# A change to a kernel

A Trainium2 kernel in raw Bass. Each change is traced through the code before it is run; then its result is given, and at the end why.

## The inputs

From the reference program:

~~~python
kernel_name = 'mk_dlrm_tower_d1_rec_r8_a25f33'
~~~

The reference program's inputs, by name, type and shape:

~~~text
dense_ctx: float32 [512, 16]
ids: int32 [512, 32]
tbl_0: float32 [125000, 64]
tbl_1: float32 [125000, 64]
tbl_2: float32 [125000, 64]
tbl_3: float32 [1250, 64]
tbl_4: float32 [1000, 64]
tbl_5: float32 [12500, 64]
tbl_6: float32 [12500, 64]
tbl_7: float32 [12500, 64]
tbl_8: float32 [1250, 64]
tbl_9: float32 [1250, 64]
tbl_10: float32 [1000, 64]
tbl_11: float32 [1250, 64]
tbl_12: float32 [1250, 64]
tbl_13: float32 [1000, 64]
tbl_14: float32 [1250, 64]
tbl_15: float32 [1250, 64]
tbl_16: float32 [1000, 64]
tbl_17: float32 [1250, 64]
tbl_18: float32 [1250, 64]
tbl_19: float32 [1000, 64]
tbl_20: float32 [1250, 64]
tbl_21: float32 [1250, 64]
tbl_22: float32 [1250, 64]
tbl_23: float32 [1250, 64]
tbl_24: float32 [1250, 64]
tbl_25: float32 [12500, 64]
tbl_26: float32 [1250, 64]
tbl_27: float32 [12500, 64]
tbl_28: float32 [12500, 64]
tbl_29: float32 [1250, 64]
tbl_30: float32 [12500, 64]
tbl_31: float32 [1250, 64]
W_top1: float32 [272, 512]
b_top1: float32 [512]
W_top2: float32 [512, 256]
b_top2: float32 [256]
W_top3: float32 [256, 1]
L0_rec_W0: float32 [128, 1024]
L0_rec_b0: float32 [128]
L0_rec_W1: float32 [128, 4096]
L0_rec_b1: float32 [128]
~~~

## The kernel

This version passes the check below. Lines that stand in the diff are not repeated here, as marked.

~~~python
import concourse.bass as bass
from concourse import mybir
from contextlib import ExitStack
import numpy as np
B = 512
M = 32
D = 64
O = 128
HALF = M // 2
SHIFTS = 4
LAST = 4
PAIRS = SHIFTS * HALF + LAST
GRAM = HALF // 2
COLS = PAIRS + GRAM + 1
VCOLS = PAIRS + 1
# ... lines 16 to 24 stand in the diff
DENSE = 16
BANK = 512
W1_PARTS = (0, 2, 8, 16, 24, 32)
def build(nc, table, ids, base, w1t, w0p, w0x, w0g, cin_b, top1, top1d, top2, top3, b_top, dense, out):
    F32, I32 = mybir.dt.float32, mybir.dt.int32
    ALU, ACT = mybir.AluOpType, mybir.ActivationFunctionType
    with ExitStack() as ctx:
        def sb(name, cols, dt=F32):
            return ctx.enter_context(nc.sbuf_tensor(name, [128, cols], dt))
        def sem(name):
            return ctx.enter_context(nc.semaphore(name))
# ... lines 36 to 45 stand in the diff
        w0p_sb = sb("w0p_sb", 4 * VCOLS)
# ... lines 47 to 56 stand in the diff
        top1_at, top1d_at = 0, 2 * TOP1
        top2_at = top1d_at + 128
        dense_at = top2_at + 4 * TOP2
        z_at = dense_at + B
        hid1, hid2 = prod[0:2], prod[2]
        psum = ctx.enter_context(nc.psum_tensor("psum", [128, 8 * BANK], F32))
        def bank(n, col=0, cols=BANK, part=0, parts=128):
            return psum[part:part + parts, n * BANK + col:n * BANK + col + cols]
        XT = 0
# ... lines 66 to 71 stand in the diff
        W_BANKS = (ACC, ACC + 1, SPARE)
        ids_in_sb = sem("ids_in_sb")
        w0p_in_sb, w0x_in_sb = sem("w0p_in_sb"), sem("w0x_in_sb")
        w1_in_sb = [sem(f"w1_in_sb{n}") for n in range(len(W1_PARTS) - 1)]
        small_in_sb = sem("small_in_sb")
        top_in_sb = sem("top_in_sb")
# ... lines 78 to 84 stand in the diff
        prod_ready = sem("prod_ready")
        fills_ready = sem("fills_ready")
        w0_ready = sem("w0_ready")
# ... lines 88 to 102 stand in the diff
        stored = sem("stored")
        W_PARTS = [(16, 17, 19, 21), (21, 22, 24, 26), (26, 28, 30, 32)]
        TOP_DMAS = 3 + 2 * TOP1 // 128
        W_ROWS = 10
        V_GROUPS = -(-VCOLS // 4)
        COPIER = [n % 3 // 2 for n in range(V_GROUPS)]
        def wait(eng, s, n):
            if n > 0:
                eng.wait_ge(s, n)
        block = ctx.enter_context(nc.Block())
        @block.sync
        def _(sp):
            sp.dma_start(at(t_sb, ids_in, [[1, idx.shape[1]]]).bitcast(I32), ids).then_inc(ids_in_sb, 16)
            sp.dma_start(at(t_sb, pair_in, [[1, 2 * 4 * VCOLS]]), w0p).then_inc(w0p_in_sb, 16)
            for n, (x0, x1) in enumerate(zip(W1_PARTS, W1_PARTS[1:])):
                sp.dma_start(w1_sb[:, x0 * O:x1 * O], w1t[:, x0 * O:x1 * O]).then_inc(w1_in_sb[n], 16)
            sp.dma_start(cin_bias[:, 0:2], cin_b).then_inc(small_in_sb, 16)
            sp.dma_start(top_bias[:, :], b_top).then_inc(small_in_sb, 16)
            sp.wait_ge(u_done, 2 * M)
            sp.dma_start(w0g_sb[:, :], w0g).then_inc(w0g_in_sb, 16)
            sp.dma_start(w1_sb[:, top1_at:top1_at + 2 * TOP1], top1).then_inc(top_in_sb, 16)
            sp.dma_start(w1_sb[:, top2_at:top2_at + 4 * TOP2], top2).then_inc(top_in_sb, 16)
            sp.dma_start(top3_sb[:, :], top3).then_inc(top_in_sb, 16)
            for j in range(TOP1 // 128):
                sp.dma_start(w1_sb[32 * j:32 * j + DENSE, top1d_at:top1d_at + 128], top1d[:, 128 * j:128 * (j + 1)])\
                    .then_inc(top_in_sb, 16)
                sp.dma_start(w1_sb[32 * j:32 * j + DENSE, dense_at:dense_at + B], dense).then_inc(top_in_sb, 16)
            sp.wait_ge(l3_ready, 2)
            row = prod[3][:, :].ap[0][0]
# ... lines 132 to 143 stand in the diff
                c = (s * TILES + 2 * t) * D
# ... lines 145 to 152 stand in the diff
                pe.wait_ge(prod_ready, 2 * u + g + 1)
            for n in range(2):
                wait(pe, t_copied[n], copied(n, 4 * u + v - 1))
            for n in range(2):
                for p in range(2):
                    j = 4 * (v % 2) + 2 * p + n
                    x, y = (SUB // 2 * g + j) * 2 * M + HALF, 4 * j * COLS
# ... lines 160 to 204 stand in the diff
            for e in range(2):
                if part in (None, e):
                    last = dve.tensor_tensor(at(p, e * COLS, [[2 * COLS, SUB], [HALF, SHIFTS], [1, HALF]]),
                                             at(x, x0, [[M, SUB], [0, SHIFTS], [1, HALF]]),
                                             at(x, x0 + SHIFTS * e, [[M, SUB], [1, SHIFTS], [1, HALF]]), ALU.mult)
            if part in (None, 2):
                last = dve.tensor_tensor(at(p, SHIFTS * HALF, [[2 * COLS, SUB], [COLS, 2], [1, LAST]]),
                                         at(x, x0, [[M, SUB], [LAST, 2], [1, LAST]]),
                                         at(x, x0 + HALF // 2, [[M, SUB], [LAST, 2], [1, LAST]]), ALU.mult)
                last.then_inc(prod_ready, 1)
            return last
        def weight_products(pe, x):
            if x in W1_PARTS:
                pe.wait_ge(w1_in_sb[W1_PARTS.index(x)], 16)
            k, y = divmod(x, HALF)
            w = w1_sb[:, x * O:(x + 1) * O]
            if x == 0:
                pe.wait_ge(w0_ready, 1)
            wait(pe, u_cross, x - 1)
            pe.matmul(bank(W_BANKS[2 * x % 3], 0, 4 * VCOLS), w, w0p_sb[:, :], start=True, stop=True)\
                .then_inc(u_done, 1)
            c = (2 * k * HALF + y) * HALF
            if x == 0:
                pe.wait_ge(w0_ready, 2)
            wait(pe, u_pairs, x)
            pe.matmul(bank(W_BANKS[(2 * x + 1) % 3], 0, HALF * HALF), w, w0x_sb[:, c:c + HALF * HALF],
                      start=True, stop=True).then_inc(u_done, 1)
        def copy_pairs(act, x):
            act.wait_ge(u_done, 2 * x + 1)
            src = at(psum, W_BANKS[2 * x % 3] * BANK, [[VCOLS, 4], [1, VCOLS]])
            act.activation(at(t_sb, coef_t_at + x, [[M, 4], [128, VCOLS]]), src, ACT.Copy).then_inc(u_pairs, 1)
        def copy_cross(dve, x):
            dve.wait_ge(u_done, 2 * x + 2)
            dve.tensor_copy(cross[:, x * HALF * HALF:(x + 1) * HALF * HALF],
                            bank(W_BANKS[(2 * x + 1) % 3], 0, HALF * HALF)).then_inc(u_cross, 1)
        XS, KS = HALF * HALF, HALF ** 3
        def add_cross(eng, e, i, k, dims, src, src_dims):
            dst = coef_t_at + i * 128 + 2 * M * e + HALF + HALF * k
            return eng.tensor_tensor(at(t_sb, dst, dims), at(t_sb, dst, dims), at(cross, src, src_dims), ALU.add)
        def fold_first(eng, shifts, step):
            for e in range(2):
                mine = [s for s in shifts if s // SHIFTS == e]
                for k in range(2 if mine else 0):
                    last = add_cross(eng, e, mine[0] % SHIFTS * HALF, k,
                                     [[HALF * 128, len(mine)], [128, HALF], [1, HALF]],
                                     k * KS + mine[0] * HALF, [[HALF, len(mine)], [XS, HALF], [1, HALF]])
            for e in range(2 if 0 in shifts else 0):
                last = add_cross(eng, e, SHIFTS * HALF, 0, [[HALF, 2], [128, LAST], [1, HALF]],
                                 LAST * e * XS + HALF // 2 * HALF, [[KS, 2], [XS, LAST], [1, HALF]])
            last.then_inc(step, 1)
        def fold_second(eng, shifts, step):
            for s in shifts:
                e, i = divmod(s, SHIFTS)
                for h, n in ((0, HALF - s), (HALF - s, s)) if s else ():
                    last = add_cross(eng, e, i * HALF + h, 0, [[HALF, 2], [128, n], [1, HALF]],
                                     (h + s) % HALF * XS + (HALF - s) * HALF, [[KS, 2], [XS, n], [1, HALF]])
            for e in range(2 if 0 in shifts else 0):
                last = add_cross(eng, e, SHIFTS * HALF, 0, [[HALF, 2], [128, LAST], [1, HALF]],
                                 (HALF // 2 + LAST * e) * XS + HALF // 2 * HALF, [[KS, 2], [XS, LAST], [1, HALF]])
            last.then_inc(step, 1)
        def transpose_coef(pe, n):
            if n < HALF and n % 4 == 0:
                pe.wait_ge(fold_step, 2 + n // 4)
            if n >= 4:
                pe.wait_ge(coef_ready[COPIER[n - 4]], COPIER[:n - 3].count(COPIER[n - 4]))
            for i in range(4 * n, min(4 * n + 4, VCOLS)):
# ... lines 271 to 309 stand in the diff
            pool.wait_ge(ident_zero, 1)
# ... lines 311 to 320 stand in the diff
                    pool.indirect_dma_start(rows[:, c:c + D], None, table[:, :],
                                            bass.IndirectOffsetOnAxis(ap=idx[:, g:g + 1], axis=0))\
                        .then_inc(gathered[s], 16)
        @block.tensor
        def _(pe):
            pe.wait_ge(ident_ready, 1)
            for n in range(10):
                pe.matmul(bank(TG, 0, 128), ident[:, :], ident[:, :], start=True, stop=True)
# ... lines 329 to 382 stand in the diff
                                     start=False, stop=(n == 1))
                    if n == 1:
                        last.then_inc(l1_done, 1)
            for j in range(TOP2 // 128):
                for n in range(TOP1 // 128):
                    if j == 0:
                        pe.wait_ge(l1_ready, n + 1)
                    c = top2_at + n * TOP2 + 128 * j
                    last = pe.matmul(bank(ACC + j), w1_sb[:, c:c + 128],
                                     hid1[n // 2][:, n % 2 * B:(n % 2 + 1) * B], start=(n == 0), stop=(n == 3))
                last.then_inc(l2_done, 1)
            for n in range(TOP2 // 128):
                pe.wait_ge(l2_ready, n + 1)
                for j in range(4):
                    c = n * B + j * B // 4
                    last = pe.matmul(bank(L3, 0, B // 4, 32 * j, 1), top3_sb[:, n:n + 1],
                                     hid2[:, c:c + B // 4], start=(n == 0), stop=(n == 1), tile_position=(0, 32 * j))
            last.then_inc(l3_done, 1)
        @block.scalar
        def _(act):
            def pairs(start, end):
                for x in range(start, end):
# ... lines 405 to 462 stand in the diff
                               bias=top_bias[:, j:j + 1]).then_inc(l1_ready, 1)
            for j in range(TOP2 // 128):
                act.wait_ge(l2_done, j + 1)
                act.activation(hid2[:, j * B:(j + 1) * B], bank(ACC + j), ACT.Relu,
                               bias=top_bias[:, 4 + j:5 + j]).then_inc(l2_ready, 1)
            act.wait_ge(l3_done, 1)
            for j in range(2):
                last = act.activation(at(prod[3], 0, [[1, B // 4]], 32 * j, 1), bank(L3, 0, B // 4, 32 * j, 1), ACT.Copy)
            last.then_inc(l3_ready, 1)
        @block.vector
        def _(dve):
            dve.wait_ge(ids_in_sb, 32)
            n = idx.shape[1]
            dve.tensor_tensor(idx[:, :], at(t_sb, ids_in, [[1, n]]).bitcast(I32),
                              at(t_sb, base_in, [[1, n]]).bitcast(I32), ALU.add).then_inc(idx_ready, 1)
            dve.wait_ge(w0p_in_sb, 16)
            n = 4 * VCOLS
            dve.tensor_tensor(w0p_sb[:, :], t_sb[:, pair_in:pair_in + n], t_sb[:, pair_in + n:pair_in + 2 * n],
                              ALU.add).then_inc(w0_ready, 1)
            dve.wait_ge(w0x_in_sb, 16)
            n = HALF * HALF
            dve.tensor_tensor(at(w0x_sb, 0, [[2 * n, 2], [n, 2], [1, n]]), at(t_sb, cross_in, [[n, 2], [0, 2], [1, n]]),
                              at(t_sb, cross_in + 2 * n, [[n, 2], [0, 2], [1, n]]), ALU.add).then_inc(w0_ready, 1)
            def cross_copies(start, end):
                for x in range(start, end):
                    copy_cross(dve, x)
            for n in range(8):
                cross_copies(n, n + 1)
                last = dve.memset(at(prod[n // 2], COLS * (1 + SUB * (n % 2)) - 1, [[COLS, SUB]]), 1.0)
            last.then_inc(fills_ready, 1)
# ... lines 493 to 513 stand in the diff
            dve.wait_ge(fold_step, 1)
            for i in range(SHIFTS):
# ... lines 516 to 533 stand in the diff
            last.then_inc(l3_ready, 1)
def _pairs():
    out = np.zeros((2, 2, PAIRS, 2), np.int64)
    for e in range(2):
        for k in range(2):
            at = [(h, (h + s) % HALF) for s in range(SHIFTS * e, SHIFTS * (e + 1)) for h in range(HALF)]
            at += [(h, h + HALF // 2) for h in range(LAST * e, LAST * (e + 1))]
            out[e, k] = np.array(at) + HALF * k
    return out.reshape(4, PAIRS, 2)
def kernel(**inputs):
    import concourse.bacc as bacc
    from concourse import mybir as _mybir
    from concourse.bass_utils import run_bass_kernel_spmd
# ... lines 547 to 553 stand in the diff
    pairs = _pairs()
    w0p = np.zeros((O, 2, 4, VCOLS), w0.dtype)
    w0p[:, 0, :, :PAIRS] = w0[:, pairs[..., 0], pairs[..., 1]]
    other = pairs[..., 0] != pairs[..., 1]
    w0p[:, 1, :, :PAIRS][:, other] = w0[:, pairs[..., 1], pairs[..., 0]][:, other]
    w0p[:, 0, 0, PAIRS] = a["L0_rec_b0"]
    lo, hi = slice(0, HALF), slice(HALF, M)
    w0x = np.stack([w0[:, lo, hi], w0[:, hi, lo], w0[:, hi, lo].transpose(0, 2, 1), w0[:, lo, hi].transpose(0, 2, 1)], axis=1)
    w0g = w0.reshape(O, M, 2, 2, GRAM).transpose(3, 2, 1, 4, 0).reshape(128, GRAM * O)
    arrays = {
        "table": np.concatenate(tables, axis=0),
        "ids": ids,
        "base": base,
        "w1t": w1.transpose(2, 1, 0).reshape(O, M * O),
        "w0p": w0p.reshape(O, -1),
        "w0x": w0x.reshape(O, -1),
        "w0g": w0g,
        "cin_b": np.stack([a["L0_rec_b0"], a["L0_rec_b1"]], axis=1),
        "top1": a["W_top1"][:2 * O].reshape(2, O, TOP1).transpose(1, 0, 2).reshape(O, -1),
        "top1d": a["W_top1"][2 * O:],
        "top2": a["W_top2"].reshape(4, 128, TOP2).transpose(1, 0, 2).reshape(128, -1),
        "top3": a["W_top3"].reshape(2, 128).T,
        "b_top": np.concatenate([a["b_top1"].reshape(4, 128), a["b_top2"].reshape(2, 128)], axis=0).T,
        "dense": a["dense_ctx"].T,
    }
    arrays = {name: np.ascontiguousarray(x) for name, x in arrays.items()}
    nc = bacc.Bacc("TRN2", target_bir_lowering=False, num_devices=1)
    args = [nc.dram_tensor(name, x.shape, _mybir.dt.from_np(x.dtype), kind="ExternalInput").ap()
            for name, x in arrays.items()]
    out = nc.dram_tensor("out", (4, B // 4), _mybir.dt.float32, kind="ExternalOutput").ap()
    build(nc, *args, out)
    r = run_bass_kernel_spmd(nc, [arrays], core_ids=[0])
    return r.results[0]["out"].reshape(B, 1)
~~~

## The check

Each version is built for the chip and then run in the instruction-level simulator with its race detector on. The run must end, and the outputs must be finite and agree with the reference within bounds. A version can fail by a data race, a semaphore race, a deadlock, NaN or inf, wrong values, a read of memory that it has not written, or a refusal by the build. The simulator fills memory that was never written with NaN and refuses most reads of bytes that still belong to an earlier tile.

## Change 1, to the kernel above

~~~diff
--- before.py
+++ after.py
@@ -16,9 +16,10 @@
 UNIT = 32
 SUB = UNIT // 2
 GROUP = 8
-UNITS = 4
-CHUNK = UNIT * UNITS
-CHUNKS = B // CHUNK
+UNITS = B // UNIT
+SLOTS = 8
+ROW_SLOTS = 4
+AHEAD = 4
 PER_GATHER = 128 // M
 TILES = UNIT // PER_GATHER
 TOP1, TOP2 = 512, 256
@@ -36,10 +37,10 @@
         def at(t, col, dims, part=0, parts=128):
             row = t[:, :].ap[0][0]
             return bass.AP(t[:, :].tensor, part * row + col, [[row, parts]] + dims)
-        t_sb = sb("t_sb", 2 * COLS * CHUNK)
+        t_sb = sb("t_sb", SLOTS * COLS * UNIT)
         coef = sb("coef", VCOLS * O)
-        coef_t_at = COLS * CHUNK
-        rows = sb("rows", UNITS * TILES * D)
+        coef_t_at = SLOTS // 2 * COLS * UNIT
+        rows = sb("rows", ROW_SLOTS * TILES * D)
         prod = [sb(f"prod{n}", SUB // 2 * 4 * COLS) for n in range(4)]
         xx = [sb(f"xx{n}", SUB * 2 * M) for n in range(2)]
         w1_sb = sb("w1_sb", M * O)
@@ -47,10 +48,12 @@
         w0x_sb = sb("w0x_sb", 2 * 2 * HALF * HALF)
         w0g_sb = w0x_sb
         ident = sb("ident", 128)
+        fold4 = sb("fold4", 3 * UNIT)
+        acc_sb = [sb(f"acc_sb{n}", 2 * O) for n in range(2)]
         cin_bias = sb("cin_bias", 4)
         top_bias = sb("top_bias", 6)
         top3_sb = sb("top3_sb", 2)
-        idx = sb("idx", UNITS * CHUNKS * TILES, I32)
+        idx = sb("idx", UNITS * TILES, I32)
         cross = coef
         pair_in, cross_in, base_in = 0, 2 * 4 * VCOLS, 2 * 4 * VCOLS + 4 * HALF * HALF
         ids_in = base_in + idx.shape[1]
@@ -66,6 +69,7 @@
         SPARE = 1
         TG = 2
         ACC = 6
+        Z = SPARE
         L1 = XT
         L3 = TG + 2
         C_BANKS = (ACC, ACC + 1, SPARE, TG)
@@ -78,7 +82,7 @@
         w0g_in_sb = sem("w0g_in_sb")
         idx_ready = sem("idx_ready")
         ident_zero, ident_ready = sem("ident_zero"), sem("ident_ready")
-        gathered = [sem(f"gathered{s}") for s in range(UNITS)]
+        gathered = [sem(f"gathered{s}") for s in range(ROW_SLOTS)]
         xt_done = sem("xt_done")
         xx_ready = sem("xx_ready")
         gram_ready = sem("gram_ready")
@@ -88,15 +92,16 @@
         bias_ready = sem("bias_ready")
         t_done = sem("t_done")
         t_copied = [sem(f"t_copied{p}") for p in range(2)]
-        cin1_done = sem("cin1_done")
-        t_free = sem("t_free")
+        cin_done = sem("cin_done")
+        acc_copied = sem("acc_copied")
+        z_done, z_copied = sem("z_done"), sem("z_copied")
+        fold4_step, fold4_ready = sem("fold4_step"), sem("fold4_ready")
         u_done = sem("u_done")
         u_pairs = sem("u_pairs")
         u_cross = sem("u_cross")
         fold_step = sem("fold_step")
         coef_tr = sem("coef_tr")
         coef_ready = [sem(f"coef_ready{n}") for n in range(2)]
-        acc_free = sem("acc_free")
         l1_done, l1_ready = sem("l1_done"), sem("l1_ready")
         l2_done, l2_ready = sem("l2_done"), sem("l2_ready")
         l3_done, l3_ready = sem("l3_done"), sem("l3_ready")
@@ -132,12 +137,12 @@
             sp.dma_start(out, bass.AP(prod[3][:, :].tensor, 0, [[32 * row, 4], [1, B // 4]])).then_inc(stored, 16)
             sp.wait_ge(stored, 16)
         def copier(group, p):
-            return int(p == 1 and group % 2 == 1 and group // 4 != UNITS - 1)
+            return int(p == 1 and group % 2 == 1 and group // 4 != AHEAD - 1)
         def copied(n, groups):
             return sum(copier(i, p) == n for i in range(groups) for p in range(2))
-        def transpose_rows(pe, q, s):
-            u = UNITS * q + s
-            pe.wait_ge(gathered[s], (q + 1) * 16 * TILES)
+        def transpose_rows(pe, u):
+            s = u % ROW_SLOTS
+            pe.wait_ge(gathered[s], (u // ROW_SLOTS + 1) * 16 * TILES)
             wait(pe, xx_ready, 2 * u)
             wait(pe, gram_ready, 2 * u)
             for t in range(TILES // 2):
@@ -145,8 +150,7 @@
                 last = pe.matmul(bank(XT, 128 * t, 128), rows[:, c:c + 2 * D], ident[:, :],
                                  is_transpose=True, start=True, stop=True)
             last.then_inc(xt_done, 1)
-        def t_group(pe, q, s, v):
-            u = UNITS * q + s
+        def t_group(pe, u, v):
             g = v // 2
             if v % 2 == 0:
                 pe.wait_ge(gram_ready, 2 * u + g + 1)
@@ -160,45 +164,44 @@
                     for k in range(2):
                         for r in range(2):
                             last = pe.matmul(bank(TG + 2 * (v % 2) + r, 2 * n * COLS, 2 * COLS, 32 * (2 * p + k), M),
-                                             xx[s % 2][D * r:D * (r + 1), x:x + M],
-                                             prod[2 * (s % 2) + g][D * r:D * (r + 1),
+                                             xx[u % 2][D * r:D * (r + 1), x:x + M],
+                                             prod[2 * (u % 2) + g][D * r:D * (r + 1),
                                                                    y + 2 * k * COLS:y + 2 * (k + 1) * COLS],
                                              start=True, stop=True)
             last.then_inc(t_done, 1)
-        def copy_t(eng, copy, n, q, t_at, s, v):
-            u = UNITS * q + s
+        def t_at(u):
+            return u % SLOTS * COLS * UNIT
+        def copy_t(eng, copy, n, u, v):
             for p in range(2):
                 if copier(4 * u + v, p) != n:
                     continue
-                if s == 0:
-                    wait(eng, t_free, q)
+                if SLOTS // 2 <= u < SLOTS:
+                    eng.wait_ge(coef_tr, V_GROUPS)
+                wait(eng, cin_done, u - SLOTS + 1)
                 eng.wait_ge(t_done, 4 * u + v + 1)
                 for e in range(2):
                     src = at(psum, (TG + 2 * (v % 2)) * BANK + e * COLS, [[1, COLS], [BANK, 2], [2 * COLS, 2]], D * p, D)
-                    dst = at(t_sb, t_at + s * UNIT + v * GROUP + 4 * p, [[CHUNK, COLS], [2, 2], [1, 2]], D * e, D)
+                    dst = at(t_sb, t_at(u) + v * GROUP + 4 * p, [[UNIT, COLS], [2, 2], [1, 2]], D * e, D)
                     last = copy(dst, src)
                 last.then_inc(t_copied[n], 1)
-        def act_copy_t(act, q, t_at, s, v):
-            copy_t(act, lambda o, i: act.activation(o, i, ACT.Copy), 0, q, t_at, s, v)
-        def dve_copy_t(dve, q, t_at, s, v):
-            copy_t(dve, dve.tensor_copy, 1, q, t_at, s, v)
-        def act_xx(act, q, s, g):
-            u = UNITS * q + s
+        def act_copy_t(act, u, v):
+            copy_t(act, lambda o, i: act.activation(o, i, ACT.Copy), 0, u, v)
+        def dve_copy_t(dve, u, v):
+            copy_t(dve, dve.tensor_copy, 1, u, v)
+        def act_xx(act, u, g):
             act.wait_ge(xt_done, u + 1)
             wait(act, t_done, 4 * (u - 1))
             src = at(psum, XT * BANK + g * SUB // 2 * M, [[HALF, SUB], [0, 2], [1, HALF]])
-            dst = at(xx[s % 2], g * SUB // 2 * 2 * M, [[M, SUB], [HALF, 2], [1, HALF]])
+            dst = at(xx[u % 2], g * SUB // 2 * 2 * M, [[M, SUB], [HALF, 2], [1, HALF]])
             act.activation(dst, src, ACT.Copy).then_inc(xx_ready, 1)
-        def act_gram(act, q, s, g):
-            u = UNITS * q + s
+        def act_gram(act, u, g):
             act.wait_ge(xt_done, u + 1)
             wait(act, t_done, 4 * (u - 2) + 2 * (g + 1))
             src = at(psum, XT * BANK + g * SUB // 2 * M, [[HALF, SUB], [GRAM, 2], [1, GRAM]])
-            dst = at(prod[2 * (s % 2) + g], PAIRS, [[2 * COLS, SUB], [COLS, 2], [1, GRAM]])
+            dst = at(prod[2 * (u % 2) + g], PAIRS, [[2 * COLS, SUB], [COLS, 2], [1, GRAM]])
             act.activation(dst, src, ACT.Copy).then_inc(gram_ready, 1)
-        def products(dve, q, s, g, part=None):
-            u = UNITS * q + s
-            p, x, x0 = prod[2 * (s % 2) + g], xx[s % 2], g * SUB // 2 * 2 * M
+        def products(dve, u, g, part=None):
+            p, x, x0 = prod[2 * (u % 2) + g], xx[u % 2], g * SUB // 2 * 2 * M
             if part in (None, 0):
                 dve.wait_ge(xx_ready, 2 * u + g + 1)
                 wait(dve, t_done, 4 * (u - 2) + 2 * (g + 1))
@@ -271,39 +274,60 @@
                 c = coef_t_at + i * 128
                 last = pe.matmul(bank(C_BANKS[n % 4], (i - 4 * n) * 128, 128), t_sb[:, c:c + 128],
                                  ident[:, :], is_transpose=True, start=True, stop=True)
-            last.then_inc(coef_tr if n < V_GROUPS - 1 else t_free, 1)
+            last.then_inc(coef_tr, 1)
         def copy_coef(eng, copy, n):
             if n == COPIER.index(COPIER[n]):
                 eng.wait_ge(fold_step, 1 + SHIFTS)
             c = min(4, VCOLS - 4 * n) * O
-            if n < V_GROUPS - 1:
-                eng.wait_ge(coef_tr, n + 1)
-            else:
-                eng.wait_ge(t_free, 1)
+            eng.wait_ge(coef_tr, n + 1)
             copy(coef[:, 4 * n * O:4 * n * O + c], bank(C_BANKS[n % 4], 0, c)).then_inc(coef_ready[COPIER[n]], 1)
-        CIN = [(ACC + 1, w0g_sb, i * O, (PAIRS + i) * CHUNK, i == 0, i == GRAM - 1) for i in range(GRAM)]
-        CIN += [(ACC, coef, i * O, (i if i < PAIRS else COLS - 1) * CHUNK, i == 0, i == VCOLS - 1) for i in range(VCOLS)]
-        def cin(pe, c, t_at, part):
+        STEPS = UNITS - AHEAD
+        PARTS = 4 * (UNITS - 1) // STEPS
+        def acc(u):
+            return (ACC + u % 2) * BANK
+        def cin_part(pe, u, part):
             if part == 0:
                 for n in range(2):
-                    pe.wait_ge(t_copied[n], copied(n, (c + 1) * UNITS * 4))
-                wait(pe, acc_free, 2 * c)
+                    pe.wait_ge(t_copied[n], copied(n, 4 * (u + 1)))
+                wait(pe, acc_copied, u - 1)
                 for n in range(2):
                     pe.wait_ge(coef_ready[n], COPIER.count(n))
-            for n, w, wc, tc, first, end in CIN[len(CIN) * part // 4:len(CIN) * (part + 1) // 4]:
-                last = pe.matmul(bank(n, 0, CHUNK), w[:, wc:wc + O], t_sb[:, t_at + tc:t_at + tc + CHUNK],
-                                 start=first, stop=end)
-                if end:
-                    last.then_inc(cin1_done if n == ACC + 1 else t_free, 1)
-        def copy_z(act, q):
-            for n, done in ((1, cin1_done), (0, t_free)):
-                act.wait_ge(done, q + 2 - n)
-                act.activation(at(w1_sb, z_at + (1 - n) * B + q * CHUNK, [[1, CHUNK]]), bank(ACC + n, 0, CHUNK),
-                               ACT.Identity, bias=cin_bias[:, 3 - n:4 - n]).then_inc(acc_free, 1)
-        def chunk(step, q, final=False):
-            for s in range(UNITS):
-                step(q, s, [(q, s + n) if s + n < UNITS else (None if final else (q + 1, s + n - UNITS))
-                            for n in range(3)])
+                for i in range(GRAM):
+                    cin_tile(pe, u, i % 4, 0, PAIRS + i, w0g_sb[:, i * O:(i + 1) * O], i < 4, i >= GRAM - 4)
+            for i in range(VCOLS * part // 4, VCOLS * (part + 1) // 4):
+                last = cin_tile(pe, u, i % 4, 1, i if i < PAIRS else COLS - 1, coef[:, i * O:(i + 1) * O],
+                                i < 4, i >= VCOLS - 4)
+            if part == 3:
+                last.then_inc(cin_done, 1)
+        def cin_tile(pe, u, j, n, col, w, start, stop):
+            c = t_at(u) + col * UNIT
+            return pe.matmul(at(psum, acc(u) + n * O, [[1, O]], UNIT * j, UNIT), t_sb[:, c:c + UNIT], w,
+                             start=start, stop=stop, tile_position=(0, UNIT * j))
+        def copy_acc(eng, copy, u):
+            eng.wait_ge(cin_done, u + 1)
+            wait(eng, z_done, u - 1)
+            copy(acc_sb[u % 2][:, :], at(psum, acc(u), [[1, 2 * O]])).then_inc(acc_copied, 1)
+        def fold_z(pe, u):
+            pe.wait_ge(acc_copied, u + 1)
+            if u == 0:
+                pe.wait_ge(fold4_ready, 1)
+            wait(pe, z_copied, u)
+            for n in range(2):
+                last = pe.matmul(bank(Z, n * UNIT, UNIT), acc_sb[u % 2][:, n * O:(n + 1) * O],
+                                 fold4[:, 0:UNIT], start=True, stop=True)
+            last.then_inc(z_done, 1)
+        def copy_z(act, u):
+            act.wait_ge(z_done, u + 1)
+            for n in range(2):
+                last = act.activation(at(w1_sb, z_at + n * B + u * UNIT, [[1, UNIT]]),
+                                      bank(Z, n * UNIT, UNIT),
+                                      ACT.Identity, bias=cin_bias[:, 2 + n:3 + n])
+            last.then_inc(z_copied, 1)
+        def ended(u, g):
+            n = PARTS * (u - AHEAD)
+            return [x for x in range(UNITS - 1) if (n <= 4 * x + 3 < n + 2 if g else n - PARTS + 2 <= 4 * x + 3 < n)]
+        def late(u):
+            return u >= UNITS - 4
         @block.gpsimd
         def _(pool):
             pool.memset(ident[:, :], 0.0).then_inc(ident_zero, 1)
@@ -311,10 +335,10 @@
             pool.affine_select(out=ident[:, :], in_=ident[:, :], compare_op=ALU.not_equal, fill=1.0, base=0,
                                pattern=[[-1, 128]], channel_multiplier=1).then_inc(ident_ready, 1)
             pool.wait_ge(idx_ready, 1)
-            for u in range(CHUNKS * UNITS):
-                s = u % UNITS
-                if u >= UNITS:
-                    pool.wait_ge(xt_done, u - UNITS + 1)
+            for u in range(UNITS):
+                s = u % ROW_SLOTS
+                if u >= ROW_SLOTS:
+                    pool.wait_ge(xt_done, u - ROW_SLOTS + 1)
                 for n in range(TILES):
                     c = (s * TILES + n) * D
                     g = u * TILES + n
@@ -329,54 +353,72 @@
             def weights(start, end):
                 for x in range(start, end):
                     weight_products(pe, x)
+            def l1_dense(pe, j):
+                pe.matmul(bank(L1 + j), w1_sb[32 * j:32 * j + DENSE, top1d_at:top1d_at + 128],
+                          w1_sb[32 * j:32 * j + DENSE, dense_at:dense_at + B], start=True, stop=False)
             weights(0, W_ROWS)
-            transpose_rows(pe, 0, 0)
+            transpose_rows(pe, 0)
             weights(W_ROWS, W_PARTS[0][0])
-            transpose_rows(pe, 0, 1)
+            transpose_rows(pe, 1)
             pe.wait_ge(fills_ready, 1)
-            for s, (x0, x1, x2, x3) in enumerate(W_PARTS):
-                t_group(pe, 0, s, 0)
-                t_group(pe, 0, s, 1)
+            for u, (x0, x1, x2, x3) in enumerate(W_PARTS):
+                t_group(pe, u, 0)
+                t_group(pe, u, 1)
                 weights(x0, x1)
-                t_group(pe, 0, s, 2)
+                t_group(pe, u, 2)
                 weights(x1, x2)
-                t_group(pe, 0, s, 3)
+                t_group(pe, u, 3)
                 weights(x2, x3)
-                transpose_rows(pe, (s + 2) // UNITS, (s + 2) % UNITS)
+                transpose_rows(pe, u + 2)
             for v in range(4):
-                t_group(pe, 0, 3, v)
+                t_group(pe, AHEAD - 1, v)
             pe.wait_ge(u_pairs, M)
             pe.wait_ge(u_cross, M)
             for n in range(V_GROUPS):
                 if n == C_BANKS.index(TG):
                     for p in range(2):
-                        pe.wait_ge(t_copied[p], copied(p, UNITS * 4 - 1))
+                        pe.wait_ge(t_copied[p], copied(p, AHEAD * 4 - 1))
                 transpose_coef(pe, n)
                 if n == V_GROUPS - 4:
-                    transpose_rows(pe, 1, 1)
+                    transpose_rows(pe, AHEAD + 1)
             n = max(n for n in range(V_GROUPS) if C_BANKS[n % 4] == TG)
             pe.wait_ge(coef_ready[COPIER[n]], COPIER[:n + 1].count(COPIER[n]))
             pe.wait_ge(w0g_in_sb, 16)
-            def step(q, s, ahead, last_at):
-                for v in range(4):
-                    t_group(pe, q, s, v)
-                if ahead[2]:
-                    transpose_rows(pe, *ahead[2])
-                cin(pe, q - 1, last_at, s)
-            for c in range(1, CHUNKS):
-                chunk(lambda q, s, ahead: step(q, s, ahead, (q - 1) % 2 * COLS * CHUNK), c, final=c == CHUNKS - 1)
+            def parts(start, end):
+                for n in range(start, end):
+                    cin_part(pe, n // 4, n % 4)
+                    if n % 4 == 3 and n > 4:
+                        fold_z(pe, n // 4 - 1)
+            for u in range(AHEAD, UNITS):
+                p = PARTS * (u - AHEAD)
+                t_group(pe, u, 0)
+                t_group(pe, u, 1)
+                parts(p, p + 2)
+                t_group(pe, u, 2)
+                t_group(pe, u, 3)
+                if u + 2 < UNITS and not late(u + 2):
+                    transpose_rows(pe, u + 2)
+                if u + 1 < UNITS and late(u + 1):
+                    transpose_rows(pe, u + 1)
+                parts(p + 2, p + PARTS)
+            last_u = UNITS - 1
             pe.wait_ge(top_in_sb, TOP_DMAS * 16)
-            pe.wait_ge(xx_ready, 2 * CHUNKS * UNITS)
-            pe.wait_ge(gram_ready, 2 * CHUNKS * UNITS)
+            pe.wait_ge(xx_ready, 2 * UNITS)
+            pe.wait_ge(gram_ready, 2 * UNITS)
             for n in range(2):
-                pe.wait_ge(t_copied[n], copied(n, CHUNKS * UNITS * 4 - 1))
+                pe.wait_ge(t_copied[n], copied(n, UNITS * 4 - 1))
+            cin_part(pe, last_u, 0)
+            cin_part(pe, last_u, 1)
+            fold_z(pe, last_u - 1)
+            cin_part(pe, last_u, 2)
+            cin_part(pe, last_u, 3)
             for j in range(TOP1 // 128):
-                pe.matmul(bank(L1 + j), w1_sb[32 * j:32 * j + DENSE, top1d_at:top1d_at + 128],
-                          w1_sb[32 * j:32 * j + DENSE, dense_at:dense_at + B], start=True, stop=False)
-            for part in range(4):
-                cin(pe, c, c % 2 * COLS * CHUNK, part)
+                if j != Z - L1:
+                    l1_dense(pe, j)
+            fold_z(pe, last_u)
+            pe.wait_ge(z_copied, UNITS)
+            l1_dense(pe, Z - L1)
             for n in range(2):
-                pe.wait_ge(acc_free, 2 * CHUNKS - 1 + n)
                 for j in range(TOP1 // 128):
                     c = top1_at + n * TOP1 + 128 * j
                     last = pe.matmul(bank(L1 + j), w1_sb[:, c:c + 128], w1_sb[:, z_at + n * B:z_at + (n + 1) * B],
@@ -405,58 +447,62 @@
                     copy_pairs(act, x)
             act.dma_start(at(t_sb, base_in, [[1, idx.shape[1]]]).bitcast(I32), base).then_inc(ids_in_sb, 16)
             act.dma_start(at(t_sb, cross_in, [[1, 4 * HALF * HALF]]), w0x).then_inc(w0x_in_sb, 16)
-            def rows_pieces(q, s):
-                return [(f, q, s, g) for f in (act_xx, act_gram) for g in range(2)]
+            def rows_pieces(u):
+                return [(f, u, g) for f in (act_xx, act_gram) for g in range(2)]
             def piece(pieces, n):
-                for f, q, s, g in pieces[:n]:
-                    f(act, q, s, g)
+                for f, u, g in pieces[:n]:
+                    f(act, u, g)
                 del pieces[:n]
             pairs(0, W_ROWS)
-            pieces = rows_pieces(0, 0)
+            pieces = rows_pieces(0)
             piece(pieces, 2)
             for x in range(W_ROWS, W_PARTS[0][0]):
                 pairs(x, x + 1)
                 piece(pieces, 1)
-            for s, (x0, x1, x2, x3) in enumerate(W_PARTS):
-                pieces = rows_pieces(0, s + 1)
+            for u, (x0, x1, x2, x3) in enumerate(W_PARTS):
+                pieces = rows_pieces(u + 1)
                 piece(pieces, 2)
-                act_copy_t(act, 0, 0, s, 0)
+                act_copy_t(act, u, 0)
                 piece(pieces, 1)
-                act_copy_t(act, 0, 0, s, 1)
+                act_copy_t(act, u, 1)
                 for x in range(x0, x3):
                     if x == x1:
-                        act_copy_t(act, 0, 0, s, 2)
+                        act_copy_t(act, u, 2)
                     if x == x2:
-                        act_copy_t(act, 0, 0, s, 3)
+                        act_copy_t(act, u, 3)
                     pairs(x, x + 1)
                     piece(pieces, 1)
             for v in range(4):
-                act_copy_t(act, 0, 0, 3, v)
+                act_copy_t(act, AHEAD - 1, v)
                 if v == 1:
-                    act_xx(act, 1, 0, 0)
-            pieces = rows_pieces(1, 0)[1:]
+                    act_xx(act, AHEAD, 0)
+            pieces = rows_pieces(AHEAD)[1:]
             for n in range(V_GROUPS):
                 if COPIER[n] == 0:
                     copy_coef(act, lambda o, i: act.activation(o, i, ACT.Copy), n)
                     piece(pieces, 1)
             for g in range(2):
-                act_xx(act, 1, 1, g)
-            def step(q, s, ahead, t_at):
-                for g in range(2):
-                    act_copy_t(act, q, t_at, s, 2 * g)
-                    act_copy_t(act, q, t_at, s, 2 * g + 1)
-                    if ahead[1]:
-                        act_gram(act, *ahead[1], g)
-                if ahead[2]:
-                    act_xx(act, *ahead[2], 0)
-                    act_xx(act, *ahead[2], 1)
-                if s == UNITS - 1:
-                    copy_z(act, q - 1)
+                act_xx(act, AHEAD + 1, g)
             act.wait_ge(bias_ready, 1)
             act.wait_ge(u_done, 2 * M)
-            for c in range(1, CHUNKS):
-                chunk(lambda q, s, ahead: step(q, s, ahead, q % 2 * COLS * CHUNK), c, final=c == CHUNKS - 1)
-            copy_z(act, c)
+            for u in range(AHEAD, UNITS):
+                for g in range(2):
+                    act_copy_t(act, u, 2 * g)
+                    act_copy_t(act, u, 2 * g + 1)
+                    if u + 1 < UNITS and not late(u + 1):
+                        act_gram(act, u + 1, g)
+                    for x in ended(u, g):
+                        if x > 0:
+                            copy_z(act, x - 1)
+                if u + 2 < UNITS and not late(u + 2):
+                    act_xx(act, u + 2, 0)
+                    act_xx(act, u + 2, 1)
+                if u + 1 < UNITS and late(u + 1):
+                    for g in range(2):
+                        act_xx(act, u + 1, g)
+                        act_gram(act, u + 1, g)
+            for x in range(UNITS - 3, UNITS):
+                copy_z(act, x)
             for j in range(TOP1 // 128):
                 act.wait_ge(l1_done, j + 1)
                 act.activation(hid1[j // 2][:, j % 2 * B:(j % 2 + 1) * B], bank(L1 + j), ACT.Relu,
@@ -493,21 +539,21 @@
             dve.wait_ge(fills_ready, 1)
             cross_copies(8, W_ROWS)
             for n in range(6):
-                products(dve, 0, 0, n // 3, n % 3)
+                products(dve, 0, n // 3, n % 3)
                 cross_copies(W_ROWS + n, W_ROWS + n + 1)
-            for s, (x0, x1, x2, x3) in enumerate(W_PARTS):
-                products(dve, 0, s + 1, 0, 0)
-                dve_copy_t(dve, 0, 0, s, 1)
+            for u, (x0, x1, x2, x3) in enumerate(W_PARTS):
+                products(dve, u + 1, 0, 0)
+                dve_copy_t(dve, u, 1)
                 cross_copies(x0, x1)
-                products(dve, 0, s + 1, 0, 1)
+                products(dve, u + 1, 0, 1)
                 cross_copies(x1, x2)
-                products(dve, 0, s + 1, 0, 2)
-                products(dve, 0, s + 1, 1, 0)
-                dve_copy_t(dve, 0, 0, s, 3)
+                products(dve, u + 1, 0, 2)
+                products(dve, u + 1, 1, 0)
+                dve_copy_t(dve, u, 3)
                 cross_copies(x2, x2 + 1)
-                products(dve, 0, s + 1, 1, 1)
+                products(dve, u + 1, 1, 1)
                 cross_copies(x2 + 1, x3)
-                products(dve, 0, s + 1, 1, 2)
+                products(dve, u + 1, 1, 2)
             dve.wait_ge(u_pairs, M)
             dve.wait_ge(u_cross, M)
             fold_first(dve, range(2 * SHIFTS), fold_step)
@@ -516,18 +562,29 @@
                 fold_second(dve, (i, SHIFTS + i), fold_step)
             copies = [n for n in range(V_GROUPS) if COPIER[n] == 1]
             for n in range(6):
-                products(dve, 1, 0, n // 3, n % 3)
+                products(dve, AHEAD, n // 3, n % 3)
                 for m in copies[n:n + 1]:
                     copy_coef(dve, dve.tensor_copy, m)
-            def step(q, s, ahead, t_at):
-                for g in range(2):
-                    dve_copy_t(dve, q, t_at, s, 2 * g + 1)
-                    if ahead[1]:
-                        products(dve, *ahead[1], g)
+            dve.wait_ge(ident_ready, 1)
+            dve.tensor_tensor(at(fold4, UNIT, [[UNIT, 2], [1, UNIT]]), at(ident, 0, [[UNIT, 2], [1, UNIT]]),
+                              at(ident, 2 * UNIT, [[UNIT, 2], [1, UNIT]]), ALU.add).then_inc(fold4_step, 1)
+            dve.wait_ge(fold4_step, 1)
+            dve.tensor_tensor(fold4[:, 0:UNIT], fold4[:, UNIT:2 * UNIT], fold4[:, 2 * UNIT:3 * UNIT], ALU.add)\
+                .then_inc(fold4_ready, 1)
             dve.wait_ge(small_in_sb, 32)
             dve.tensor_scalar(cin_bias[:, 2:4], cin_bias[:, 0:2], float(D), None, ALU.mult).then_inc(bias_ready, 1)
-            for c in range(1, CHUNKS):
-                chunk(lambda q, s, ahead: step(q, s, ahead, q % 2 * COLS * CHUNK), c, final=c == CHUNKS - 1)
+            for u in range(AHEAD, UNITS):
+                for g in range(2):
+                    dve_copy_t(dve, u, 2 * g + 1)
+                    if u + 1 < UNITS and not late(u + 1):
+                        products(dve, u + 1, g)
+                    for x in ended(u, g):
+                        copy_acc(dve, dve.tensor_copy, x)
+                if u + 1 < UNITS and late(u + 1):
+                    for g in range(2):
+                        products(dve, u + 1, g)
+            copy_acc(dve, dve.tensor_copy, UNITS - 2)
+            copy_acc(dve, dve.tensor_copy, UNITS - 1)
             dve.wait_ge(l3_done, 1)
             for j in range(2, 4):
                 last = dve.tensor_copy(at(prod[3], 0, [[1, B // 4]], 32 * j, 1), bank(L3, 0, B // 4, 32 * j, 1))
@@ -547,7 +604,7 @@
     a = {name: np.asarray(x) for name, x in inputs.items()}
     tables = [a[f"tbl_{f}"] for f in range(M)]
     starts = np.cumsum([0] + [t.shape[0] for t in tables])[:-1].astype(np.int32)
-    ids = a["ids"].reshape(CHUNKS * UNITS, TILES // 2, 2, 2, 2, M).transpose(2, 4, 5, 0, 1, 3).reshape(128, -1)
+    ids = a["ids"].reshape(UNITS, TILES // 2, 2, 2, 2, M).transpose(2, 4, 5, 0, 1, 3).reshape(128, -1)
     base = np.ascontiguousarray(np.broadcast_to(np.tile(starts, PER_GATHER)[:, None], ids.shape))
     w0 = a["L0_rec_W0"].reshape(O, M, M)
     w1 = a["L0_rec_W1"].reshape(O, M, O)
~~~

### Trace

1. Hunks in order.
- Constants: `UNITS` becomes 16; `SLOTS = 8`, `ROW_SLOTS = 4`, `AHEAD = 4` are new.
- `t_sb` becomes 8 unit slots; `rows` and `idx` are renamed in size; `fold4` and `acc_sb` are added.
- `Z = SPARE` (bank 1). Semaphores `cin_done`, `acc_copied`, `z_done`, `z_copied`, `fold4_*` replace `cin1_done`, `t_free`, `acc_free`.
- `coef_tr` now counts every coefficient group. `cin_part`, `copy_acc`, `fold_z`, `copy_z` replace `cin` and the old `copy_z`.
- GpSimd, TensorE, ScalarE and VectorE loops are re-planned; `ids` is reshaped.

2. Sizes. PAIRS = 68, GRAM = 8, COLS = 77, VCOLS = 69, V_GROUPS = 18. `t_sb` is 8*77*32 = 19712 columns, equal to the old 2*77*128. `coef_t_at` = 9856 in both. `idx` is 16*8 = 128 columns in both. The growth is 96 + 512 columns, 2432 bytes per partition. The sum is 48768 columns, 195072 bytes, below the roughly 208 KiB usable. Space closes.

3. Staging under slot 0. `base_in` = 1576 and `ids_in` = 1704, ending at 1832, lie within slot 0 (0 to 2463). Could unit 0's copy overwrite them before the adds read them? The copy waits `t_done`. PE has passed `w0_ready` 1 and 2 by then, and the index add is ordered through `idx_ready`, the gathers and `gathered`. The staged data is consumed first.

4. Slot reuse. Units 4 to 7 land on transposed coefficients. `eng.wait_ge(coef_tr, V_GROUPS)` needs 18, and `transpose_coef` increments once for each n from 0 to 17. Unit 8 waits `cin_done` 1, whose producer read slot 0; unit 15 waits 8, covering unit 7. The increment sits on the last matmul of part 3, and matmuls complete in program order. Both copying engines execute these waits. No overwrite.

5. Accumulation. Each cin matmul has a [128,32] stationary operand, a [128,128] moving operand, and output at partitions 32j with `tile_position=(0, 32*j)`. Bank `acc(u)` is 6 or 7, gram in columns 0..127 and pairs in 128..255. Can one group's start destroy the other? The Trainium skill, on PSUM, states that the first-matmul flag clears bits over the bank and written quadrants, not data. Gram starts at i = 0..3 and stops at 4..7, so each quadrant's gram group is finished before the pairs group starts. Pairs stop at i = 65..68, on j = 1, 2, 3, 0, each quadrant's last. Parts split at 17, 34, 51, 69, so no tile is lost. These are column tiles with full rows, so the row-tile bank clash does not arise.

6. Fold. `fold4` columns 32..95 receive `ident` 0..63 plus 64..127; their two halves then sum to 1 where p % 32 == b. `fold4_step` separates the two adds, `ident_ready` precedes the first, and both inputs start at partition 0. `acc_sb.T @ fold4` therefore gives [O,32], summing the four quadrants. Gram goes to `z_at` with bias column 2, pairs to `z_at + B` with column 3, matching the removed code. The column offset `u*UNIT` matches the copied order `v*8+4p+2r+n`.

7. Buffer orders. `cin_part(u,0)` waits `acc_copied` u-1, so unit u-2's bank is drained. `copy_acc(u)` waits `z_done` u-1, so `fold_z(u-2)` has read `acc_sb[u%2]`. `fold_z(u)` waits `z_copied` u, so bank 1 has been read. First use of banks 6, 7 and 1 follows all `coef_ready`, so the coefficient copies are out. Reads and writes of each bank are ordered.

8. Counting the schedule. PARTS = 4*15//12 = 5; twelve steps make 60 parts, units 0..14. At u=4 parts 0..4 run; at u=15, 55..59. The highest unit touched is 14, so each cin uses an already copied unit. `ended(5,0)` = [0]; `ended(6,0)` = [1]; `ended(6,1)` = [2]; `ended(15,1)` = [13]. VectorE then adds copies 14 and 15. ScalarE runs `copy_z` to 12 in the loop and 13..15 after it. PE folds to 13 in the loop, then 14 and 15. All counts reach 16.

9. Does the interleaving deadlock? At u=6, part 11 triggers `fold_z(1)`, needing `acc_copied` 2 and `z_copied` 1. VectorE issues `copy_acc(1)` after `dve_copy_t(6,1)` and `products(7,0)`. PE has already issued groups 0 and 1; `xx_ready` 15 comes from ScalarE's step 5, using rows transposed in PE's step 5. ScalarE reaches `copy_z(0)` after the same two groups and `act_gram(7,0)`, whose needs are likewise past. A trigger in a tail needs the copy four parts earlier, placed at or before `ended(u,1)`, after groups PE has issued. No cycle appears.

10. Late units. Row 11 is transposed at u=9; its xx runs at u=9, its gram at u=10. At u=10 no row is transposed. At u=11 PE transposes row 12 after group 3, waiting `xx_ready` and `gram_ready` 24, both produced. ScalarE and VectorE process unit 12 only after their step 11 copies and `ended` work, so PE's tail is not starved. u=14 handles row 15. Gathers wait `xt_done` u-3, so each `rows` slot is free.

11. Ending. Dense L1 takes banks 0, 2 and 3, after `xx_ready`, `gram_ready` and full `t_copied`. Bank 1 is withheld until `z_copied` 16, which also covers every z column the top layer reads. The removed `acc_free` wait is replaced by that and by `acc_copied` 16 inside `fold_z(15)`, which frees banks 6 and 7 for layer two. z occupies `w1_sb` 2688..3711, clear of the top DMAs ending at 2687; ScalarE's `u_done` 64 wait keeps it after the w1 reads.

12. Nothing examined remains open. The riskiest new access is bank 1, shared between PE's fold and ScalarE's z copy and then by dense L1; `wait(pe, z_copied, u)` and `pe.wait_ge(z_copied, UNITS)` close it. The forecast is that the version passes.

Verdict before the run: it passes the check (chance of passing: 88 in 100).

### Result

The version passed the check. It also gave the right result on a Trainium2 chip.

## Why change 1 passed

A near version failed with a data race:

~~~text
PsumBankConflict: PSUM bank conflict (core 0): PE WRITE(psum) and the earlier Activation READ(psum) both use PSUM bank 1, partitions 0-31, and nothing orders them: the earlier instruction is Activation instruction #161 and engine PE is only synchronized with Activation instructions through #151.
Prior Instruction I-3774 : ACT Activation out=[dt.float32@w1_sb_set+3200:[[4096, 128], [1, 32]]] in=[dt.float32@psum_set+544:[[4096, 128], [1, 32]], dt.float32@cin_bias_set+3:[[4, 128], [1, 1]], 1, 0] func=ActivationFunctionType.Identity  update:S[z_copied]++1
[cut]
~~~

From that version to this one:

~~~diff
--- before.py
+++ after.py
@@ -312,7 +312,7 @@
             if u == 0:
                 pe.wait_ge(fold4_ready, 1)
-            wait(pe, z_copied, u - 1)
+            wait(pe, z_copied, u)
             for n in range(2):
-                last = pe.matmul(bank(Z, (2 * (u % 2) + n) * UNIT, UNIT), acc_sb[u % 2][:, n * O:(n + 1) * O],
+                last = pe.matmul(bank(Z, n * UNIT, UNIT), acc_sb[u % 2][:, n * O:(n + 1) * O],
                                  fold4[:, 0:UNIT], start=True, stop=True)
             last.then_inc(z_done, 1)
@@ -321,9 +321,10 @@
             for n in range(2):
                 last = act.activation(at(w1_sb, z_at + n * B + u * UNIT, [[1, UNIT]]),
-                                      bank(Z, (2 * (u % 2) + n) * UNIT, UNIT),
+                                      bank(Z, n * UNIT, UNIT),
                                       ACT.Identity, bias=cin_bias[:, 2 + n:3 + n])
             last.then_inc(z_copied, 1)
-        def ends(u):
-            return range(max(0, PARTS * (u - AHEAD) // 4), PARTS * (u - AHEAD + 1) // 4)
+        def ended(u, g):
+            n = PARTS * (u - AHEAD)
+            return [x for x in range(UNITS - 1) if (n <= 4 * x + 3 < n + 2 if g else n - PARTS + 2 <= 4 * x + 3 < n)]
         def late(u):
             return u >= UNITS - 4
@@ -491,5 +492,5 @@
                     if u + 1 < UNITS and not late(u + 1):
                         act_gram(act, u + 1, g)
-                    for x in ends(u - 1) if g == 0 else ():
+                    for x in ended(u, g):
                         if x > 0:
                             copy_z(act, x - 1)
@@ -501,7 +502,6 @@
                         act_xx(act, u + 1, g)
                         act_gram(act, u + 1, g)
-            for x in range(UNITS - 3, UNITS - 1):
+            for x in range(UNITS - 3, UNITS):
                 copy_z(act, x)
-            copy_z(act, UNITS - 1)
             for j in range(TOP1 // 128):
                 act.wait_ge(l1_done, j + 1)
@@ -579,5 +579,5 @@
                     if u + 1 < UNITS and not late(u + 1):
                         products(dve, u + 1, g)
-                    for x in ends(u - 1) if g == 0 else ():
+                    for x in ended(u, g):
                         copy_acc(dve, dve.tensor_copy, x)
                 if u + 1 < UNITS and late(u + 1):
~~~

The riskiest place is bank 1 (`Z = SPARE`): PE writes it in `fold_z`, ScalarE reads it in `copy_z`. Both `copy_z` reads must finish before the next fold writes. The line that ensures this is `wait(pe, z_copied, u)`: `fold_z(1)` needs `z_copied` 1, which the second `copy_z(0)` activation posts.

The near version had `wait(pe, z_copied, u - 1)` and alternated column pairs by `u % 2`. For u = 1 that waits for 0, which is no wait. The message's read is at psum+544, that is bank 1 column 32, and its output is `w1_sb_set+3200` = 2688 + 512 + 0*32. So it is `copy_z(0)` with n = 1. The PE instruction is not named; it is likely `fold_z(1)`, writing columns 64 to 127, since `fold_z(0)` precedes the read through `z_done` and `fold_z(2)` waits for `z_copied` 1.

The columns are disjoint but the bank is the same. The rule is in both the message and the Trainium skill's PSUM page: two engines conflict by bank and 32-partition quadrant, not by address. With the full wait, alternating columns are no longer needed. The moved `ended` copies bring `copy_acc` and `copy_z` forward; whether the wait alone would do is not run.

The trace in hindsight. The forecast was right. Step 7 decided it: "`fold_z(u)` waits `z_copied` u, so bank 1 has been read", and step 12 named the same access as the riskiest. The recounts agree: 48768 columns, five parts per step, `ended(6,1)` = [2], `fold_z(13)` at part 59, z columns 2688 to 3711. Step 11's "full `t_copied`" holds through `cin_part(pe, last_u, 0)`, although the wait before it counts only 63 groups. No step rests on left-out lines. The pass agrees with the quadrant-wise accumulation of step 5 and with the deadlock walk of steps 9 and 10, which was argued largely from samples of the loop.

To carry over. When a PSUM bank is written by TensorE and drained by another engine in a loop, check that each write waits for the previous drain of that bank in the 32-partition quadrants it writes; alternating columns inside the bank does not allow a wait one round looser.
